# A change to a kernel

A Trainium2 kernel in raw Bass for eight cores. Each change is traced through the code before it is run; then its result is given, and at the end why.

## The inputs

From the reference program:

~~~python
kernel_name = 'mk_prb_d1_jaxref_r8_5e906a'
~~~

The reference program's inputs, by name, type and shape, before any split over the cores:

~~~text
L0_attn_x: float32 [2, 1024, 512]
L0_attn_Wq: float32 [512, 16, 32]
L0_attn_bq: float32 [16, 32]
L0_attn_Wk: float32 [512, 16, 8]
L0_attn_bk: float32 [16, 8]
L0_attn_Wv: float32 [512, 16, 8]
L0_attn_bv: float32 [16, 8]
L0_ffn_w1: float32 [1792, 512]
L0_ffn_w1_scale: float32 [14, 4]
L0_ffn_w3: float32 [1792, 512]
L0_ffn_w3_scale: float32 [14, 4]
L0_ffn_w2: float32 [512, 1792]
L0_ffn_w2_scale: float32 [4, 14]
~~~

## The kernel

This version passes the check below. Parts that the changes do not touch are left out, as marked.

~~~python
from contextlib import ExitStack
import concourse.bass as bass
from concourse import mybir
F32 = mybir.dt.float32
BF16 = mybir.dt.bfloat16
F32R = mybir.dt.float32r
ALU = mybir.AluOpType
ACT = mybir.ActivationFunctionType
AX = mybir.AxisListType
CORES = 8
P = 128
EPS = 1e-5
WARM_UP, WARM_UP_MORE = 3, 9
GATE, UP, DOWN = 0, 1, 2
def fused_block(nc: bass.Bass, x, scales, biases, wq, wkv_all, w_all, out):
    T, E = x.shape
    NBLK, _, MATS, _ = w_all.shape
    KB = E // P
    TILES = T // P
    DH = wkv_all.shape[3]
    REP = wq.shape[2] // DH
    HKV = 8
    D = DH // HKV
    SCALES = MATS * KB
    BANK = 512
    QKV = 3 * DH
    GU_RING, DN_RING, H_RING = 4, 4, 4
    LAST = NBLK - 1
    BIAS_LO = 32
    BY_MATRIX = 3
    assert TILES == 2 and T <= BANK and DH == P and DH * REP == E == BANK and TILES * 2 * DH <= BANK
    assert NBLK * SCALES <= BANK and NBLK == 14 and biases.shape == (BIAS_LO + REP, QKV)
    STEADY = 4
    SCALE_AT = {4: [7], 5: [8, 9], 6: [10], 7: [11], 9: [12], 10: [13]}
    SPLIT_AT = {n: [n + 2] for n in range(4, NBLK - 2)}
    DN_AT = {4: [2, 3]} | {n: [n - 1] for n in range(5, NBLK - 3)} | {NBLK - 3: [NBLK - 4, NBLK - 3], NBLK - 2: [NBLK - 2, LAST]}
    DN_SCALED_BY_ACT = range(2, NBLK)
    DOWN_AT = {4: [0, 1], 5: [2, 3]} | {n: [n - 2] for n in range(6, NBLK)}
    EXP_STEP = 8
    LN_STEPS = ["stats0", "moments0", "less_mean0", "stats1", "moments1", "half", "guess", "square", "newton", "rstd"]
    VALUES_READ = 10
    x_tiles = x.rearrange("(t p) e -> t p e", p=P)
    out_tiles = out.rearrange("(t p) e -> t p e", p=P)
    def upto(blocks, n):
        return sum(b <= n for b in blocks)
    def gu_count(n, m):
        return 2 * n + m + 1 if n < BY_MATRIX else BY_MATRIX + n + 1
    with ExitStack() as ctx:
        def sb(name, shape, dt=F32):
            return ctx.enter_context(nc.sbuf_tensor(name, shape, dt))
        def ps(name, shape):
            return ctx.enter_context(nc.psum_tensor(name, shape, F32))
        def sem(name):
            return ctx.enter_context(nc.semaphore(name))
# ... lines 55 to 68 left out
        wkv = sb("wkv", [P, KB, 2, DH])
        wqkv_hi = sb("wqkv_hi", [P, KB, 3, DH], F32R)
        wqkv_lo = sb("wqkv_lo", [P, KB, 3, DH], F32R)
        scale_row = sb("scale_row", [P, NBLK * SCALES])
        bias_raw = sb("bias_raw", [BIAS_LO + REP, QKV])
        bias_parts = sb("bias_parts", [BIAS_LO + REP, QKV], F32R)
        scale = sb("scale", [P, NBLK, SCALES])
        warm_up = sb("warm_up", [P, BANK], BF16)
        ident = sb("ident", [P, P])
        ones = sb("ones", [P, P])
        ones_r = sb("ones_r", [BIAS_LO + REP, P], F32R)
        query = sb("query", [P, TILES, DH])
# ... lines 81 to 92 left out
        ps_g = ps("ps_g", [P, 2, BANK])
        ps_u = ps("ps_u", [P, 2, BANK])
        ps_y = ps("ps_y", [P, TILES, BANK])
        ps_kv = ps("ps_kv", [P, TILES, 2 * DH])
        ps_scale = ps("ps_scale", [P, BANK])
        KB_HALVES = (slice(0, KB // 2), slice(KB // 2, KB))
        x_turned = [b.rearrange("p (kb t) -> p kb t", t=T) for b in (ps_y[:, 0], ps_u[:, 1])]
        scale_ps = ps_scale[:, 0:NBLK * SCALES].rearrange("p (n s) -> p n s", n=NBLK)
        OUT_PIECES = [(0, slice(0, E), ps_y[:, 0]), (1, slice(0, E // 2), ps_kv[:, 0, 0:E // 2]),
                      (1, slice(E // 2, E), ps_scale[:, 0:E // 2])]
        x_in = [sem(f"x_in{t}") for t in range(TILES)]
        gate_in = [sem(f"gate_in{n}") for n in range(NBLK)]
        up_in = [sem(f"up_in{n}") for n in range(NBLK)]
        dn_in = [sem(f"dn_in{n}") for n in range(NBLK)]
# ... lines 107 to 112 left out
        xhi_act_done, xhi_dve_done, xlo_done, ones_r_set, bias_hi_done, bias_lo_done = (
            sem(s) for s in ("xhi_act_done", "xhi_dve_done", "xlo_done", "ones_r_set", "bias_hi_done", "bias_lo_done"))
        scale_spread, scale_copied = (sem(s) for s in ("scale_spread", "scale_copied"))
        gu_scaled, gu_hi_done, gu_lo_done = (sem(s) for s in ("gu_scaled", "gu_hi_done", "gu_lo_done"))
        dn_scaled_dve, dn_scaled_act, dn_hi_done, dn_lo_done = (
            sem(s) for s in ("dn_scaled_dve", "dn_scaled_act", "dn_hi_done", "dn_lo_done"))
        wkv_hi_done, wkv_lo_done, wq_summed, wq_hi_done, wq_lo_done = (
            sem(s) for s in ("wkv_hi_done", "wkv_lo_done", "wq_summed", "wq_hi_done", "wq_lo_done"))
        g_done, u_done, silu_done, prod_done, hhi_done, hlo_done, y_done, tile_done, most_added, acc_done = (
            sem(s) for s in ("g_done", "u_done", "silu_done", "prod_done", "hhi_done", "hlo_done", "y_done", "tile_done",
                             "most_added", "acc_done"))
        qkv_done, query_moved, kv_moved, att_ops, exp_ready, exp_done = (
            sem(s) for s in ("qkv_done", "query_moved", "kv_moved", "att_ops", "exp_ready", "exp_done"))
        block = ctx.enter_context(nc.Block())
        def by_kb(w):
            return w.rearrange("p (kb n) -> p kb n", kb=KB)
        def scale_operand(scales_of_block, first, count):
            return scales_of_block[:, first:first + count].unsqueeze(2).broadcast_to([P, count, P])
        @block.sync
        def _(sp):
            def load_gate(n):
                sp.dma_start(w_raw[:, n, GATE], w_all[n, :, GATE]).then_inc(gate_in[n], 16)
            def load_up(n):
                sp.dma_start(w_raw[:, n, UP], w_all[n, :, UP]).then_inc(up_in[n], 16)
            def load_down(n):
                sp.dma_start(w_raw[:, n, DOWN], w_all[n, :, DOWN]).then_inc(dn_in[n], 16)
            def load_keys_values(half):
                sp.dma_start(wkv[:, KB_HALVES[half]], wkv_all[:, KB_HALVES[half]]).then_inc(kv_in[half], 16)
            def load_queries(kb):
                sp.dma_start(wq_raw[:, kb], wq[:, kb]).then_inc(q_in[kb], 16)
            for t in range(TILES):
                sp.dma_start(acc[:, t], x_tiles[t]).then_inc(x_in[t], 16)
            load_gate(0)
            load_up(0)
            load_gate(1)
            sp.wait_ge(gate_in[0], 16)
            load_up(1)
            for n in range(2, 4):
                sp.wait_ge(up_in[n - 2], 16)
                load_gate(n)
                sp.wait_ge(gate_in[n - 1], 16)
                load_up(n)
            sp.wait_ge(up_in[2], 16)
            load_keys_values(0)
            sp.wait_ge(gate_in[3], 16)
            load_keys_values(1)
            sp.wait_ge(up_in[3], 16)
            load_queries(0)
            sp.wait_ge(kv_in[0], 16)
            load_queries(1)
# ... lines 163 to 168 left out
            sp.wait_ge(q_in[2], 16)
            load_up(4)
            sp.wait_ge(q_in[3], 16)
            load_down(0)
            sp.wait_ge(gate_in[4], 16)
            load_down(1)
            sp.wait_ge(up_in[4], 16)
            load_gate(5)
            sp.wait_ge(dn_in[1], 16)
            load_up(5)
            sp.wait_ge(gate_in[5], 16)
            load_down(2)
            for n in range(6, NBLK):
                sp.wait_ge(up_in[n - 1], 16)
                load_gate(n)
                sp.wait_ge(dn_in[n - 4], 16)
                load_up(n)
                sp.wait_ge(gate_in[n], 16)
                load_down(n - 3)
            sp.wait_ge(up_in[LAST], 16)
            load_down(LAST - 2)
            sp.wait_ge(dn_in[LAST - 3], 16)
            load_down(LAST - 1)
            sp.wait_ge(dn_in[LAST - 2], 16)
            load_down(LAST)
            for i, (t, cols, _) in enumerate(OUT_PIECES):
                sp.wait_ge(acc_done, i + 1)
                sp.dma_start(out_tiles[t][:, cols], acc[:, t, cols]).then_inc(stored, 16)
            sp.wait_ge(stored, 16 * len(OUT_PIECES))
        @block.tensor
        def _(pe):
            def warm(count):
                for _i in range(count):
                    pe.matmul(ps_g[:, 0, :], warm_up[:, 0:P], warm_up[:], start=True, stop=True)
            def transpose_half(half):
                for t in (1, 0):
                    if t:
                        pe.wait_ge(xn_dve_done, 1)
                    else:
                        pe.wait_ge(xn_act_done, 1)
                    for i in range(KB // 2):
                        kb = KB_HALVES[half].start + i
                        last = pe.transpose(x_turned[half][:, i, t * P:(t + 1) * P], xn[:, t, kb * P:(kb + 1) * P], ident[:])
                last.then_inc(t_done, 1)
            def spread_scales():
                pe.wait_ge(scales_in, 16)
                pe.wait_ge(ones_set, 1)
                pe.matmul(ps_scale[:, 0:NBLK * SCALES], ones[:], scale_row[:], start=True, stop=True
                          ).then_inc(scale_spread, 1)
            def keys_values_queries_of(t):
                return ps_y[:, t, 0:QKV] if t else ps_kv[:].rearrange("p t n -> p (t n)")[:, 0:QKV]
            def spread_biases():
                pe.wait_ge(bias_lo_done, 1)
                for t in range(TILES):
                    pe.matmul(keys_values_queries_of(t), ones_r[:], bias_parts[:], start=True, stop=False)
            def keys_values_queries(t):
                cols = slice(t * P, (t + 1) * P)
                to = keys_values_queries_of(t)
                parts = [(kb, a, w) for a, w in ((xT_hi, wqkv_hi), (xT_lo, wqkv_hi), (xT_hi, wqkv_lo)) for kb in range(KB)]
                for i, (kb, a, w) in enumerate(parts):
                    if i == 0:
                        pe.wait_ge(wkv_hi_done, 1)
                        pe.wait_ge(wq_hi_done, 1)
                    if i == 2 * KB:
                        pe.wait_ge(wkv_lo_done, 1)
                        pe.wait_ge(wq_lo_done, 1)
                    last = pe.matmul(to, a[:, kb, cols], w[:, kb].rearrange("p m n -> p (m n)"), start=False,
                                     stop=(i == len(parts) - 1))
                last.then_inc(qkv_done, 1)
            def first_gate_up():
                for w, xt, m, first, final in ((gu_hi, xT_hi, GATE, True, False), (gu_hi, xT_hi, UP, True, False),
                                               (gu_lo, xT_hi, GATE, False, False), (gu_hi, xT_lo, GATE, False, True),
                                               (gu_hi, xT_lo, UP, False, False), (gu_lo, xT_hi, UP, False, True)):
                    ps_m, done = (ps_g, g_done) if m == GATE else (ps_u, u_done)
                    if first:
                        pe.wait_ge(gu_hi_done, gu_count(0, m))
                    if w is gu_lo:
                        pe.wait_ge(gu_lo_done, gu_count(0, m))
                    if xt is xT_lo and m == GATE:
                        pe.wait_ge(xlo_done, 2)
                    for kb in range(KB):
                        if first and m == GATE and kb == 0:
                            pe.wait_ge(xhi_dve_done, 1)
                        if first and m == GATE and kb == KB // 2:
                            pe.wait_ge(xhi_act_done, 1)
                        last = pe.matmul(ps_m[:, 0, 0:T], w[:, 0, m, kb * P:(kb + 1) * P], xt[:, kb, :],
                                         start=first and kb == 0, stop=final and kb == KB - 1)
                    if final:
                        last.then_inc(done, 1)
            def gate_up(n):
                for m, ps_m, done, freed in ((GATE, ps_g, g_done, silu_done), (UP, ps_u, u_done, hlo_done)):
                    if n >= 2:
                        pe.wait_ge(freed, n - 1)
                    pe.wait_ge(gu_hi_done, gu_count(n, m))
                    parts = [(kb, w, xt) for w, xt in ((gu_hi, xT_hi), (gu_hi, xT_lo), (gu_lo, xT_hi))
                             for kb in range(KB)]
                    for i, (kb, w, xt) in enumerate(parts):
                        if i == 2 * KB:
                            pe.wait_ge(gu_lo_done, gu_count(n, m))
                        last = pe.matmul(ps_m[:, n % 2, 0:T], w[:, n % GU_RING, m, kb * P:(kb + 1) * P], xt[:, kb, :],
                                         start=(i == 0), stop=(i == len(parts) - 1))
                    last.then_inc(done, 1)
            def down_parts(n):
                hi, lo = h_hi[:, n % H_RING], h_lo[:, n % H_RING]
                w_hi, w_lo = dn_hi[:, n % DN_RING], dn_lo[:, n % DN_RING]
                return [(hi, w_hi), (hi, w_lo), (lo, w_hi)]
            def down_tile(n, t, to, cols=slice(0, E), first=False, final=False):
                for i, (h, w) in enumerate(down_parts(n)):
                    last = pe.matmul(to, h[:, t * P:(t + 1) * P], w[:, cols], start=first and i == 0,
                                     stop=final and i == 2)
                return last
            def wait_down(n):
                pe.wait_ge(dn_lo_done, n + 1)
                pe.wait_ge(hlo_done, n + 1)
            def down(n):
                if n == 0:
                    pe.wait_ge(kv_moved, 1)
                wait_down(n)
                for t in range(TILES):
                    last = down_tile(n, t, ps_y[:, t], first=n == 0, final=n == LAST - 2 and t == 1)
                last.then_inc(y_done, 1)
            def last_downs():
                wait_down(LAST - 1)
                pe.wait_ge(att_ops, VALUES_READ)
                pe.wait_ge(gu_scaled, gu_count(LAST, UP))
                for t, cols, to in OUT_PIECES:
                    down_tile(LAST - 1, t, to, cols, first=t == 1)
                    if t == 0:
                        wait_down(LAST)
                    down_tile(LAST, t, to, cols, final=True).then_inc(tile_done, 1)
            pe.wait_ge(warm_up_set, 1)
            warm(WARM_UP)
            spread_scales()
            warm(WARM_UP_MORE)
            pe.wait_ge(ident_set, 1)
            for half in range(2):
                transpose_half(half)
            spread_biases()
            first_gate_up()
            for n in range(1, NBLK):
                gate_up(n)
                if n == 3:
                    for t in range(TILES):
                        keys_values_queries(t)
                for earlier in DOWN_AT.get(n, []):
                    down(earlier)
            last_downs()
        @block.scalar
        def _(act):
            def square_roots():
                act.wait_ge(ln_ops, LN_STEPS.index("moments1") + 1)
                nc.scalar.activation(std[:], mean_var[:, :, 1], ACT.Sqrt, bias=eps[:]).then_inc(sqrt_done, 1)
            def centre():
                act.wait_ge(ln_ops, LN_STEPS.index("less_mean0") + 1)
                nc.scalar.activation(xn[:, 0], acc[:, 0], ACT.Identity, bias=less_mean[:]).then_inc(centred, 1)
            def normalize():
                act.wait_ge(centred, 1)
                act.wait_ge(ln_ops, LN_STEPS.index("rstd") + 1)
                nc.scalar.mul(xn[:, 0], xn[:, 0], rstd[:, 0:1]).then_inc(xn_act_done, 1)
            def key_value_weights_hi():
                act.wait_ge(kv_in[0], 16)
                act.wait_ge(kv_in[1], 16)
                nc.scalar.copy(wqkv_hi[:, :, 0:2], wkv[:]).then_inc(wkv_hi_done, 1)
            def query_weights_hi():
                act.wait_ge(wq_summed, 1)
                nc.scalar.copy(wqkv_hi[:, :, 2], wq_sum[:]).then_inc(wq_hi_done, 1)
            def x_hi(half):
                act.wait_ge(t_done, half + 1)
                nc.scalar.copy(xT_hi[:, KB_HALVES[half]], x_turned[half]).then_inc(xhi_act_done, 1)
            def copy_scales():
                act.wait_ge(scale_spread, 1)
                nc.scalar.copy(scale[:], scale_ps).then_inc(scale_copied, 1)
            def matrix_hi(n, m):
                act.wait_ge(gu_scaled, gu_count(n, m))
                nc.scalar.copy(gu_hi[:, n, m], w_raw[:, n, m]).then_inc(gu_hi_done, 1)
            def gate_up_hi(n):
                act.wait_ge(gu_scaled, gu_count(n, UP))
                if n >= GU_RING:
                    act.wait_ge(u_done, n - GU_RING + 1)
                nc.scalar.copy(gu_hi[:, n % GU_RING], w_raw[:, n, GATE:UP + 1]).then_inc(gu_hi_done, 1)
            def down_scale(n):
                act.wait_ge(dn_in[n], 16)
                for j in range(KB):
                    w = w_raw[:, n, DOWN, j * P:(j + 1) * P]
                    s = DOWN * KB + j
                    last = nc.scalar.mul(w, w, scale[:, n, s:s + 1])
                last.then_inc(dn_scaled_act, 1)
            def down_hi(n):
                if n in DN_SCALED_BY_ACT:
                    act.wait_ge(dn_scaled_act, upto(DN_SCALED_BY_ACT, n))
                else:
                    act.wait_ge(dn_scaled_dve, n + 1)
                if n >= DN_RING:
                    act.wait_ge(y_done, n - DN_RING + 1)
                nc.scalar.copy(dn_hi[:, n % DN_RING], w_raw[:, n, DOWN]).then_inc(dn_hi_done, 1)
            def move_queries_keys_values():
                act.wait_ge(qkv_done, TILES)
                both = ps_kv[:].rearrange("p t n -> p (t n)")
                nc.scalar.copy(query[:, 0], both[:, 2 * DH:QKV]).then_inc(query_moved, 1)
                nc.scalar.copy(query[:, 1], ps_y[:, 1, 2 * DH:QKV]).then_inc(query_moved, 1)
                act.wait_ge(query_moved, TILES)
                nc.scalar.copy(ps_kv[:, 1], ps_y[:, 1, 0:2 * DH]).then_inc(kv_moved, 1)
            def silu(n):
                act.wait_ge(g_done, n + 1)
                if n >= H_RING:
                    act.wait_ge(prod_done, n - H_RING + 1)
                nc.scalar.activation(gate[:, n % H_RING], ps_g[:, n % 2, 0:T], ACT.Silu).then_inc(silu_done, 1)
            def hidden_hi(n):
                act.wait_ge(prod_done, n + 1)
                if n >= H_RING:
                    act.wait_ge(y_done, n - H_RING + 1)
                nc.scalar.copy(h_hi[:, n % H_RING], ps_u[:, n % 2, 0:T]).then_inc(hhi_done, 1)
            act.dma_start(bias_raw[:], biases).then_inc(bias_in, 16)
            act.wait_ge(row_cleared, 1)
            act.dma_start(scale_row[0:1, :], scales).then_inc(scales_in, 16)
            act.wait_ge(eps_set, 1)
            nc.scalar.activation(warm[:, 0:1], eps[:], ACT.Sqrt, bias=eps[:])
            centre()
            copy_scales()
            square_roots()
            normalize()
            matrix_hi(0, GATE)
# ... lines 391 to 395 left out
            silu(0)
            matrix_hi(2, GATE)
            matrix_hi(2, UP)
            hidden_hi(0)
            silu(1)
            gate_up_hi(3)
            hidden_hi(1)
            key_value_weights_hi()
            silu(2)
            query_weights_hi()
            silu(3)
            gate_up_hi(4)
            hidden_hi(2)
            down_hi(0)
            down_hi(1)
            down_scale(2)
            move_queries_keys_values()
            gate_up_hi(5)
            for n in range(STEADY, NBLK):
                silu(n)
                hidden_hi(n - 1)
                if n == EXP_STEP:
                    act.wait_ge(exp_ready, 1)
                    nc.scalar.activation(scores[:], scores[:], ACT.Exp, scale=float(D) ** -0.5).then_inc(exp_done, 1)
                for b in DN_AT.get(n, []):
                    if b > 2:
                        down_scale(b)
                    down_hi(b)
                for later in SPLIT_AT.get(n, []):
                    gate_up_hi(later)
            hidden_hi(LAST)
        @block.gpsimd
        def _(pool):
            def gate_up_lo(n):
                pool.wait_ge(gu_hi_done, gu_count(n, UP))
                nc.gpsimd.tensor_tensor(gu_lo[:, n % GU_RING], w_raw[:, n, GATE:UP + 1],
                                        gu_hi[:, n % GU_RING].bitcast(F32), ALU.subtract).then_inc(gu_lo_done, 1)
            def down_lo(n):
                pool.wait_ge(dn_hi_done, n + 1)
                nc.gpsimd.tensor_tensor(dn_lo[:, n % DN_RING], w_raw[:, n, DOWN], dn_hi[:, n % DN_RING].bitcast(F32),
                                        ALU.subtract).then_inc(dn_lo_done, 1)
            nc.gpsimd.memset(scale_row[:], 0.0).then_inc(row_cleared, 1)
            nc.gpsimd.memset(warm_up[:], 0.0).then_inc(warm_up_set, 1)
            nc.gpsimd.memset(eps[:], EPS).then_inc(eps_set, 1)
            nc.gpsimd.memset(ones[:], 1.0).then_inc(ones_set, 1)
            pool.wait_ge(ones_set, 1)
            nc.gpsimd.affine_select(ident[:], ones[:], pattern=[[-1, P]], base=0, channel_multiplier=1,
                                    compare_op=ALU.is_equal, fill=0.0).then_inc(ident_set, 1)
            nc.gpsimd.tensor_copy(ones_r[:], ones[0:BIAS_LO + REP, :]).then_inc(ones_r_set, 1)
            pool.wait_ge(ones_r_set, 1)
            pool.wait_ge(bias_in, 16)
            nc.gpsimd.tensor_copy(bias_parts[:], bias_raw[:]).then_inc(bias_hi_done, 1)
            pool.wait_ge(bias_hi_done, 1)
            low = bias_parts[BIAS_LO:BIAS_LO + REP]
            nc.gpsimd.tensor_tensor(low, bias_raw[BIAS_LO:BIAS_LO + REP], low.bitcast(F32), ALU.subtract
                                    ).then_inc(bias_lo_done, 1)
            pool.wait_ge(bias_lo_done, 1)
            pool.wait_ge(xn_dve_done, 1)
            for n in range(BY_MATRIX):
                for m in (GATE, UP):
                    pool.wait_ge(gu_hi_done, gu_count(n, m))
                    nc.gpsimd.tensor_tensor(gu_lo[:, n, m], w_raw[:, n, m], gu_hi[:, n, m].bitcast(F32), ALU.subtract
                                            ).then_inc(gu_lo_done, 1)
            gate_up_lo(3)
            pool.wait_ge(wkv_hi_done, 1)
            nc.gpsimd.tensor_tensor(wqkv_lo[:, :, 0:2], wkv[:], wqkv_hi[:, :, 0:2].bitcast(F32), ALU.subtract
                                    ).then_inc(wkv_lo_done, 1)
            gate_up_lo(4)
            down_lo(0)
            down_lo(1)
            gate_up_lo(5)
            for n in range(STEADY, NBLK):
                for b in DN_AT.get(n, []):
                    down_lo(b)
                for later in SPLIT_AT.get(n, []):
                    gate_up_lo(later)
        @block.vector
        def _(dve):
            def layernorm():
                def behind(*steps):
                    dve.wait_ge(ln_ops, max(LN_STEPS.index(step) + 1 for step in steps))
                dve.wait_ge(x_in[0], 16)
                nc.vector.bn_stats(stats[:, 0], acc[:, 0]).then_inc(ln_ops, 1)
# ... lines 479 to 496 left out
            def normalize():
                dve.wait_ge(ln_ops, LN_STEPS.index("rstd") + 1)
                nc.vector.tensor_scalar(xn[:, 1], acc[:, 1], mean_var[:, 1, 0:1], rstd[:, 1:2],
                                        ALU.subtract, ALU.mult).then_inc(xn_dve_done, 1)
            def x_hi(half):
                dve.wait_ge(t_done, half + 1)
                nc.vector.tensor_copy(xT_hi[:, KB_HALVES[half]], x_turned[half]).then_inc(xhi_dve_done, 1)
            def x_lo(half):
                if half:
                    dve.wait_ge(xhi_act_done, 1)
                else:
                    dve.wait_ge(xhi_dve_done, 1)
                kbs = KB_HALVES[half]
                nc.vector.tensor_tensor(xT_lo[:, kbs], x_turned[half], xT_hi[:, kbs].bitcast(F32), ALU.subtract
                                        ).then_inc(xlo_done, 1)
            def scale_matrix(n, m):
                if m == GATE:
                    dve.wait_ge(gate_in[n], 16)
                else:
                    dve.wait_ge(up_in[n], 16)
                if n == 0 and m == GATE:
                    dve.wait_ge(scale_copied, 1)
                w = by_kb(w_raw[:, n, m])
                nc.vector.tensor_tensor(w, w, scale_operand(scale_ps[:, n], m * KB, KB), ALU.mult
                                        ).then_inc(gu_scaled, 1)
            def scale_gate_up(n):
                dve.wait_ge(gate_in[n], 16)
                dve.wait_ge(up_in[n], 16)
                w = w_raw[:, n, GATE:UP + 1].rearrange("p m (kb n) -> p (m kb) n", kb=KB)
                nc.vector.tensor_tensor(w, w, scale_operand(scale_ps[:, n], 0, 2 * KB), ALU.mult).then_inc(gu_scaled, 1)
            def scale_down(n):
                dve.wait_ge(dn_in[n], 16)
                w = by_kb(w_raw[:, n, DOWN])
                nc.vector.tensor_tensor(w, w, scale_operand(scale_ps[:, n], DOWN * KB, KB), ALU.mult
                                        ).then_inc(dn_scaled_dve, 1)
            def hidden_product(n):
                dve.wait_ge(silu_done, n + 1)
                dve.wait_ge(u_done, n + 1)
                up = ps_u[:, n % 2, 0:T]
                nc.vector.tensor_tensor(up, gate[:, n % H_RING], up, ALU.mult).then_inc(prod_done, 1)
            def hidden_lo(n):
                dve.wait_ge(hhi_done, n + 1)
                if n >= H_RING:
                    dve.wait_ge(y_done, n - H_RING + 1)
                nc.vector.tensor_tensor(h_lo[:, n % H_RING], ps_u[:, n % 2, 0:T], h_hi[:, n % H_RING].bitcast(F32),
                                        ALU.subtract).then_inc(hlo_done, 1)
            def sum_query_weights():
                for kb in range(KB):
                    dve.wait_ge(q_in[kb], 16)
                nc.vector.tensor_reduce(wq_sum[:], wq_raw[:].rearrange("p kb (n r) -> p kb n r", r=REP), AX.X,
                                        ALU.add).then_inc(wq_summed, 1)
            def query_weights_lo():
                dve.wait_ge(wq_hi_done, 1)
                nc.vector.tensor_tensor(wqkv_lo[:, :, 2], wq_sum[:], wqkv_hi[:, :, 2].bitcast(F32), ALU.subtract
                                        ).then_inc(wq_lo_done, 1)
            att = [0]
            def att_op(ins):
                att[0] += 1
                ins.then_inc(att_ops, 1)
            def att_wait():
                dve.wait_ge(att_ops, att[0])
            deh = products.rearrange("p (d e h) -> p d e h", d=D, e=D)
            dhe = products.rearrange("p (d h e) -> p d h e", d=D, h=HKV)
            def key_products(t):
                if t == 0:
                    dve.wait_ge(kv_moved, 1)
                else:
                    att_wait()
                q = query[:, t].rearrange("p (d h) -> p d h", d=D)
                k = ps_kv[:, t, 0:DH].rearrange("p (e h) -> p e h", e=D)
                att_op(nc.vector.tensor_tensor(deh, q.unsqueeze(2).broadcast_to([P, D, D, HKV]),
                                               k.unsqueeze(1).broadcast_to([P, D, D, HKV]), ALU.mult))
            def score_sums(t):
                att_wait()
                att_op(nc.vector.tensor_reduce(scores[:, t], deh, AX.X, ALU.add))
            def subtract_top():
                att_wait()
                att_op(nc.vector.tensor_reduce(top[:], scores[:], AX.X, ALU.max))
                att_wait()
                nc.vector.tensor_tensor(scores[:], scores[:], top[:].unsqueeze(3).broadcast_to([P, TILES, D, D]),
                                        ALU.subtract).then_inc(exp_ready, 1)
            def softmax_total():
                dve.wait_ge(exp_done, 1)
                att_op(nc.vector.tensor_reduce(total[:], scores[:], AX.X, ALU.add))
                att_wait()
                att_op(nc.vector.reciprocal(total[:], total[:]))
            def value_products(t):
                att_wait()
                v = ps_kv[:, t, DH:2 * DH].rearrange("p (e h) -> p h e", e=D)
                att_op(nc.vector.tensor_tensor(dhe, scores[:, t].unsqueeze(2).broadcast_to([P, D, HKV, D]),
                                               v.unsqueeze(1).broadcast_to([P, D, HKV, D]), ALU.mult))
            def value_sums(t):
                att_wait()
                att_op(nc.vector.tensor_reduce(att_out[:, t].rearrange("p (d h) -> p d h", d=D), dhe, AX.X, ALU.add))
            def add_attention():
                att_wait()
                o = att_out[:].rearrange("p t (d h) -> p t d h", d=D)
                att_op(nc.vector.tensor_tensor(o, o, total[:].unsqueeze(3).broadcast_to([P, TILES, D, HKV]), ALU.mult))
                att_wait()
                a = acc[:].rearrange("p t (n r) -> p t n r", r=REP)
                att_op(nc.vector.tensor_tensor(a, a, att_out[:].unsqueeze(3).broadcast_to([P, TILES, DH, REP]),
                                               ALU.add))
# ... lines 599 to 616 left out
            for n, m in ((1, GATE), (1, UP), (2, GATE), (2, UP)):
                scale_matrix(n, m)
            hidden_product(0)
            scale_gate_up(3)
            hidden_lo(0)
            hidden_product(1)
            hidden_lo(1)
            sum_query_weights()
            scale_gate_up(4)
            query_weights_lo()
            hidden_product(2)
            hidden_lo(2)
            hidden_product(3)
            scale_down(0)
            scale_down(1)
            scale_gate_up(5)
            scale_gate_up(6)
            key_products(0)
            for n in range(STEADY, NBLK):
                hidden_lo(n - 1)
                hidden_product(n)
# ... lines 638 to 642 left out
            att_wait()
            dve.wait_ge(y_done, LAST - 1)
            nc.vector.tensor_tensor(acc[:, 1], acc[:, 1], ps_y[:, 1], ALU.add).then_inc(most_added, 1)
            for i, (t, cols, summed) in enumerate(OUT_PIECES):
# ... lines 647 to 650 left out
def kernel(L0_attn_x, L0_attn_Wq, L0_attn_bq, L0_attn_Wk, L0_attn_bk, L0_attn_Wv, L0_attn_bv,
# ... lines 652 to 655 left out
    def rows_first(w):
        n, k = w.shape
        return w.reshape(n // P, P, k // P, P).transpose(0, 3, 2, 1).reshape(n // P, P, k)
    def k_blocks(w):
        w = np.asarray(w)
        return w.reshape(w.shape[0] // P, P, -1).transpose(1, 0, 2)
    x = np.asarray(L0_attn_x)
    x_parts = x.reshape(CORES, -1, x.shape[-1])
    w1, w3, w2 = (np.asarray(w) for w in (L0_ffn_w1, L0_ffn_w3, L0_ffn_w2))
    inter, dim = w1.shape
    w_all = np.stack([rows_first(w1), rows_first(w3), w2.T.reshape(inter // P, P, dim)], axis=2)
    scales = np.concatenate([np.asarray(L0_ffn_w1_scale), np.asarray(L0_ffn_w3_scale),
                             np.asarray(L0_ffn_w2_scale).T], axis=1)
    bq, bk, bv = (np.asarray(b).reshape(-1) for b in (L0_attn_bq, L0_attn_bk, L0_attn_bv))
    kv = bk.size
    biases = np.zeros((32 + bq.size // kv, 3 * kv), np.float32)
# ... lines 672 to 681 left out
    args = [nc.dram_tensor(name, a.shape, mybir.dt.from_np(a.dtype), kind="ExternalInput").ap()
            for name, a in in_maps[0].items()]
    out = nc.dram_tensor("out", x_parts[0].shape, F32, kind="ExternalOutput").ap()
# ... lines 685 to 688 left out
~~~

## The check

Each version is built for the chip and then run in the instruction-level simulator with its race detector on. The run must end, and the outputs must be finite and agree with the reference within bounds. A version can fail by a data race, a semaphore race, a deadlock, NaN or inf, wrong values, a read of memory that it has not written, or a refusal by the build. The simulator fills memory that was never written with NaN and refuses most reads of bytes that still belong to an earlier tile. The race detector takes semaphore waits and drains, with what follows from them, as order. Queue order serves between TensorE's matmuls and transposes, except in the row-tile case below; on another engine it does not order a compute instruction's write after an earlier compute instruction's read, whatever the distance. It also counts as data races, when nothing orders them, two engines on one PSUM bank and 32-partition quadrant, reads included; two matmuls from different row tiles of one tiling mode into one bank and quadrant; and two Pool instructions in which different Q7 cores both read or both write the same 16 partitions, the cores being counted from each operand's start partition. A wait on an engine's compute instruction covers its earlier compute instructions. Most reads of SBUF or PSUM bytes last written under another tensor's name are refused, padding included.

## Change 1, to the kernel above

~~~diff
--- before.py
+++ after.py
@@ -27,15 +27,15 @@
     GU_RING, DN_RING, H_RING = 4, 4, 4
     LAST = NBLK - 1
     BIAS_LO = 32
-    BY_MATRIX = 3
+    BY_MATRIX = 4
     assert TILES == 2 and T <= BANK and DH == P and DH * REP == E == BANK and TILES * 2 * DH <= BANK
     assert NBLK * SCALES <= BANK and NBLK == 14 and biases.shape == (BIAS_LO + REP, QKV)
     STEADY = 4
-    SCALE_AT = {4: [7], 5: [8, 9], 6: [10], 7: [11], 9: [12], 10: [13]}
+    SCALE_AT = {n: [n + 3] for n in range(4, NBLK - 3)}
     SPLIT_AT = {n: [n + 2] for n in range(4, NBLK - 2)}
-    DN_AT = {4: [2, 3]} | {n: [n - 1] for n in range(5, NBLK - 3)} | {NBLK - 3: [NBLK - 4, NBLK - 3], NBLK - 2: [NBLK - 2, LAST]}
+    DN_AT = {n: [n - 1] for n in range(4, NBLK - 3)} | {NBLK - 3: [NBLK - 4, NBLK - 3], NBLK - 2: [NBLK - 2, LAST]}
     DN_SCALED_BY_ACT = range(2, NBLK)
-    DOWN_AT = {4: [0, 1], 5: [2, 3]} | {n: [n - 2] for n in range(6, NBLK)}
+    DOWN_AT = {n: [n - 2] for n in range(2, NBLK)}
     EXP_STEP = 8
     LN_STEPS = ["stats0", "moments0", "less_mean0", "stats1", "moments1", "half", "guess", "square", "newton", "rstd"]
     VALUES_READ = 10
@@ -147,16 +147,23 @@
             load_gate(1)
             sp.wait_ge(gate_in[0], 16)
             load_up(1)
-            for n in range(2, 4):
-                sp.wait_ge(up_in[n - 2], 16)
-                load_gate(n)
-                sp.wait_ge(gate_in[n - 1], 16)
-                load_up(n)
+            sp.wait_ge(up_in[0], 16)
+            load_gate(2)
+            sp.wait_ge(gate_in[1], 16)
+            load_up(2)
+            sp.wait_ge(up_in[1], 16)
+            load_down(0)
+            sp.wait_ge(gate_in[2], 16)
+            load_gate(3)
             sp.wait_ge(up_in[2], 16)
+            load_up(3)
+            sp.wait_ge(dn_in[0], 16)
+            load_down(1)
+            sp.wait_ge(gate_in[3], 16)
             load_keys_values(0)
-            sp.wait_ge(gate_in[3], 16)
+            sp.wait_ge(up_in[3], 16)
             load_keys_values(1)
-            sp.wait_ge(up_in[3], 16)
+            sp.wait_ge(dn_in[1], 16)
             load_queries(0)
             sp.wait_ge(kv_in[0], 16)
             load_queries(1)
@@ -169,25 +176,22 @@
             sp.wait_ge(q_in[2], 16)
             load_up(4)
             sp.wait_ge(q_in[3], 16)
-            load_down(0)
-            sp.wait_ge(gate_in[4], 16)
-            load_down(1)
-            sp.wait_ge(up_in[4], 16)
-            load_gate(5)
-            sp.wait_ge(dn_in[1], 16)
-            load_up(5)
-            sp.wait_ge(gate_in[5], 16)
             load_down(2)
-            for n in range(6, NBLK):
+            for n in range(5, 8):
+                sp.wait_ge(gate_in[n - 1], 16)
+                load_gate(n)
+                sp.wait_ge(up_in[n - 1], 16)
+                load_up(n)
+                sp.wait_ge(dn_in[n - 3], 16)
+                load_down(n - 2)
+            for n in range(8, NBLK):
                 sp.wait_ge(up_in[n - 1], 16)
                 load_gate(n)
-                sp.wait_ge(dn_in[n - 4], 16)
+                sp.wait_ge(dn_in[n - 3], 16)
                 load_up(n)
                 sp.wait_ge(gate_in[n], 16)
-                load_down(n - 3)
+                load_down(n - 2)
             sp.wait_ge(up_in[LAST], 16)
-            load_down(LAST - 2)
-            sp.wait_ge(dn_in[LAST - 3], 16)
             load_down(LAST - 1)
             sp.wait_ge(dn_in[LAST - 2], 16)
             load_down(LAST)
@@ -216,11 +220,9 @@
                 pe.matmul(ps_scale[:, 0:NBLK * SCALES], ones[:], scale_row[:], start=True, stop=True
                           ).then_inc(scale_spread, 1)
             def keys_values_queries_of(t):
-                return ps_y[:, t, 0:QKV] if t else ps_kv[:].rearrange("p t n -> p (t n)")[:, 0:QKV]
-            def spread_biases():
-                pe.wait_ge(bias_lo_done, 1)
-                for t in range(TILES):
-                    pe.matmul(keys_values_queries_of(t), ones_r[:], bias_parts[:], start=True, stop=False)
+                return ps_g[:, 1, 0:QKV] if t else ps_kv[:].rearrange("p t n -> p (t n)")[:, 0:QKV]
+            def spread_biases(t):
+                pe.matmul(keys_values_queries_of(t), ones_r[:], bias_parts[:], start=True, stop=False)
             def keys_values_queries(t):
                 cols = slice(t * P, (t + 1) * P)
                 to = keys_values_queries_of(t)
@@ -271,18 +273,20 @@
             def down_parts(n):
                 hi, lo = h_hi[:, n % H_RING], h_lo[:, n % H_RING]
                 w_hi, w_lo = dn_hi[:, n % DN_RING], dn_lo[:, n % DN_RING]
-                return [(hi, w_hi), (hi, w_lo), (lo, w_hi)]
+                return [(hi, w_hi), (lo, w_hi), (hi, w_lo)]
             def down_tile(n, t, to, cols=slice(0, E), first=False, final=False):
                 for i, (h, w) in enumerate(down_parts(n)):
+                    if i == 1:
+                        pe.wait_ge(hlo_done, n + 1)
+                    if i == 2:
+                        pe.wait_ge(dn_lo_done, n + 1)
                     last = pe.matmul(to, h[:, t * P:(t + 1) * P], w[:, cols], start=first and i == 0,
                                      stop=final and i == 2)
                 return last
             def wait_down(n):
-                pe.wait_ge(dn_lo_done, n + 1)
-                pe.wait_ge(hlo_done, n + 1)
+                pe.wait_ge(dn_hi_done, n + 1)
+                pe.wait_ge(hhi_done, n + 1)
             def down(n):
-                if n == 0:
-                    pe.wait_ge(kv_moved, 1)
                 wait_down(n)
                 for t in range(TILES):
                     last = down_tile(n, t, ps_y[:, t], first=n == 0, final=n == LAST - 2 and t == 1)
@@ -303,15 +307,20 @@
             pe.wait_ge(ident_set, 1)
             for half in range(2):
                 transpose_half(half)
-            spread_biases()
+            pe.wait_ge(bias_lo_done, 1)
+            spread_biases(0)
             first_gate_up()
             for n in range(1, NBLK):
                 gate_up(n)
-                if n == 3:
-                    for t in range(TILES):
-                        keys_values_queries(t)
                 for earlier in DOWN_AT.get(n, []):
                     down(earlier)
+                if n == 3:
+                    keys_values_queries(0)
+                    pe.wait_ge(silu_done, n + 1)
+                    spread_biases(1)
+                    keys_values_queries(1)
+                if n == 4:
+                    pe.wait_ge(kv_moved, 1)
             last_downs()
         @block.scalar
         def _(act):
@@ -365,9 +374,9 @@
                 act.wait_ge(qkv_done, TILES)
                 both = ps_kv[:].rearrange("p t n -> p (t n)")
                 nc.scalar.copy(query[:, 0], both[:, 2 * DH:QKV]).then_inc(query_moved, 1)
-                nc.scalar.copy(query[:, 1], ps_y[:, 1, 2 * DH:QKV]).then_inc(query_moved, 1)
+                nc.scalar.copy(query[:, 1], ps_g[:, 1, 2 * DH:QKV]).then_inc(query_moved, 1)
                 act.wait_ge(query_moved, TILES)
-                nc.scalar.copy(ps_kv[:, 1], ps_y[:, 1, 0:2 * DH]).then_inc(kv_moved, 1)
+                nc.scalar.copy(ps_kv[:, 1], ps_g[:, 1, 0:2 * DH]).then_inc(kv_moved, 1)
             def silu(n):
                 act.wait_ge(g_done, n + 1)
                 if n >= H_RING:
@@ -397,20 +406,22 @@
             matrix_hi(2, GATE)
             matrix_hi(2, UP)
             hidden_hi(0)
+            down_hi(0)
             silu(1)
-            gate_up_hi(3)
+            matrix_hi(3, GATE)
+            matrix_hi(3, UP)
             hidden_hi(1)
+            down_hi(1)
+            silu(2)
             key_value_weights_hi()
-            silu(2)
+            hidden_hi(2)
             query_weights_hi()
             silu(3)
             gate_up_hi(4)
-            hidden_hi(2)
-            down_hi(0)
-            down_hi(1)
             down_scale(2)
+            down_hi(2)
+            gate_up_hi(5)
             move_queries_keys_values()
-            gate_up_hi(5)
             for n in range(STEADY, NBLK):
                 silu(n)
                 hidden_hi(n - 1)
@@ -418,8 +429,7 @@
                     act.wait_ge(exp_ready, 1)
                     nc.scalar.activation(scores[:], scores[:], ACT.Exp, scale=float(D) ** -0.5).then_inc(exp_done, 1)
                 for b in DN_AT.get(n, []):
-                    if b > 2:
-                        down_scale(b)
+                    down_scale(b)
                     down_hi(b)
                 for later in SPLIT_AT.get(n, []):
                     gate_up_hi(later)
@@ -456,13 +466,13 @@
                     pool.wait_ge(gu_hi_done, gu_count(n, m))
                     nc.gpsimd.tensor_tensor(gu_lo[:, n, m], w_raw[:, n, m], gu_hi[:, n, m].bitcast(F32), ALU.subtract
                                             ).then_inc(gu_lo_done, 1)
-            gate_up_lo(3)
+                if n >= 2:
+                    down_lo(n - 2)
             pool.wait_ge(wkv_hi_done, 1)
             nc.gpsimd.tensor_tensor(wqkv_lo[:, :, 0:2], wkv[:], wqkv_hi[:, :, 0:2].bitcast(F32), ALU.subtract
                                     ).then_inc(wkv_lo_done, 1)
             gate_up_lo(4)
-            down_lo(0)
-            down_lo(1)
+            down_lo(2)
             gate_up_lo(5)
             for n in range(STEADY, NBLK):
                 for b in DN_AT.get(n, []):
@@ -617,21 +627,22 @@
             for n, m in ((1, GATE), (1, UP), (2, GATE), (2, UP)):
                 scale_matrix(n, m)
             hidden_product(0)
-            scale_gate_up(3)
+            scale_down(0)
+            scale_matrix(3, GATE)
             hidden_lo(0)
+            scale_matrix(3, UP)
+            scale_down(1)
             hidden_product(1)
             hidden_lo(1)
-            sum_query_weights()
-            scale_gate_up(4)
-            query_weights_lo()
             hidden_product(2)
             hidden_lo(2)
+            sum_query_weights()
+            query_weights_lo()
+            scale_gate_up(4)
             hidden_product(3)
-            scale_down(0)
-            scale_down(1)
             scale_gate_up(5)
+            key_products(0)
             scale_gate_up(6)
-            key_products(0)
             for n in range(STEADY, NBLK):
                 hidden_lo(n - 1)
                 hidden_product(n)
~~~

### Trace

1. Hunks in order.
- Constants: `BY_MATRIX` becomes 4, changing `gu_count`. `SCALE_AT` becomes {4:[7], …, 10:[13]}. `DN_AT` starts with 4:[3]. `DOWN_AT` is n:[n-2] from n=2.
- SP: downs 0 and 1 are loaded early; the later loads are re-sequenced over `gate_in`, `up_in`, `dn_in`.
- PE: tile 1's queries/keys/values move from `ps_y[:,1]` to `ps_g[:,1]`, and the bias spread is split per tile. `down_tile` waits for its parts, order hi·hi, lo·hi, hi·lo. `kv_moved` is waited at the end of n=4.
- ACT: the move reads `ps_g[:,1]`; block 3 is split by matrix; `down_hi` 0–2 come earlier.
- Pool: `down_lo(0)` and `down_lo(1)` move inside the matrix loop, and `down_lo(2)` follows `gate_up_lo(4)`.
- DVE: `scale_down(0)`, `scale_down(1)`, block 3 by matrix, and the hidden and query work are reordered.

2. Counts of `gu_scaled`. `gu_count(3,GATE)`=7, `gu_count(3,UP)`=8, `gu_count(4,·)`=9, `gu_count(5,·)`=10, `gu_count(13,·)`=18. DVE gives 6 by block 2, then 7 and 8 from `scale_matrix(3,·)`, then one each for 4..13, total 18. That meets `last_downs`' `gu_count(LAST, UP)`. ACT's hi order is 3G, 3U, 4, 5, then `SPLIT_AT` 6..13. Pool's is 0..3 by matrix, then 4, 5, 6... Both match. Slot 3 is inside the ring of four.

3. Down coverage. ACT does 0, 1, 2, then 3 at n=4, …, 9 at 10, 10 and 11 at 11, 12 and 13 at 12: each once, in order. `dn_scaled_act` is 1 for block 2 and 2 for block 3, as `upto` asks; the removed `if b > 2` is vacuous because b starts at 3. PE does 0 at n=2 through 11 at n=13, giving `y_done`=12=LAST-1, which DVE awaits. Blocks 12 and 13 belong to `last_downs`.

4. SP. Downs loaded: 0, 1, 2; n=5..7 gives 3, 4, 5; n=8..13 gives 6..11; then 12 and 13. `dn_in[n-3]` at n=8 is `dn_in[5]`, issued at n=7; at n=13 it is `dn_in[10]`, issued at n=12. The tail's `dn_in[LAST - 2]` is block 11, issued. `gate_in[4]` at n=5 refers to a load in the omitted stretch before `load_up(4)`, which the old visible code also awaited. Each load has its own semaphore, so no shared-count race arises. These SP waits depend only on DMA.

5. Does `down(0)` overwrite live transposed x in `ps_y[:,0]`? It comes after `first_gate_up`, which waits `xhi_dve_done`, `xhi_act_done` and `xlo_done` 2, so every printed reader has finished. `ps_y[:,1]` no longer holds projections, so the removed `kv_moved` wait at n==0 has nothing left to protect there.

6. Bank `ps_g[:,1]`. Its last reader before reuse is `silu(3)`; `pe.wait_ge(silu_done, n + 1)` with n=3 waits for 4 before `spread_biases(1)`. The bias matmul has `start=True` and the projection matmuls `start=False`. By the Trainium skill's PSUM page, `first_mm` clears the bits of that bank and quadrants; no other group is open there. Width 384 fits 512. `gate_up(4)` uses bank 0. The next writer is `gate_up(5)`, after `pe.wait_ge(kv_moved, 1)`. `kv_moved` follows both query copies, so all three ACT reads are covered. `silu(4)` reads bank 0 only.

7. Bank `ps_kv`. Its bias group starts before `first_gate_up`, after `bias_lo_done`, and nothing else writes there until `keys_values_queries(0)`. ACT reads columns 256:384, waits `query_moved` 2, then overwrites 256:512; this WAR is ordered. DVE `key_products(0)` waits `kv_moved`. `last_downs` waits `att_ops` before reuse.

8. Can the new early order deadlock? Engine by engine:
- DVE: `hidden_product(0)`, `scale_down(0)`, `scale_matrix(3,GATE)`, then `hidden_lo(0)` needing `hhi_done` 1. ACT does `hidden_hi(0)` before `down_hi(0)`, so both proceed.
- ACT `matrix_hi(3,UP)` needs `gu_scaled` 8, after `hidden_lo(0)`: available. ACT `hidden_hi(1)` needs `hidden_product(1)`, which needs `silu(1)`, already earlier on ACT, and `u_done` 2.
- PE `gate_up(2)` UP needs `hlo_done` 1. `down(0)` needs `dn_lo_done` 1; Pool reaches it after its block 2 splits, before block 3.
- PE `gate_up(3)` needs `hlo_done` 2 and `gu_lo_done` 8; neither needs later PE work. Pool then waits `dn_hi_done` 2, given before `silu(2)`. `down(1)` follows.

9. Next stretch. ACT `hidden_hi(2)` precedes `query_weights_hi`; DVE `hidden_lo(2)` precedes `sum_query_weights`, so there is no cycle. `silu(3)` needs `gate_up(3)`, independent of projections. PE's projections need `wkv_lo_done`, after Pool's `down_lo(1)`, and `wq_lo_done` from DVE. ACT `gate_up_hi(5)` before the move needs `gu_scaled` 10; DVE does `scale_gate_up(5)` before blocking in `key_products(0)`. `hidden_product(3)` needs `silu_done` 4 and `u_done` 4, both available. PE at n=4 needs `dn_hi_done` 3, `dn_lo_done` 3, and `gu_hi_done`/`gu_lo_done` 9; all precede the move or do not need it. ACT then gets `qkv_done` 2 and raises `kv_moved`.

10. Could moving `scale_gate_up(6)` behind `key_products(0)` close a cycle? ACT needs it in step 4, after the move, so no.

11. Middle trip n=8. ACT `gate_up_hi(10)` needs block 10, scaled at DVE step 7; `u_done`≥7 is old. `down_hi(7)` needs `y_done`≥4, given by PE n=5. Last trips: `down_hi(11)` needs 8 (PE n=9); `down_hi(12)` needs 9; `down_hi(13)` needs 10 (PE n=11). The lines holding the attention steps are omitted; their exact order is unseen.

12. Is moving the waits in `down_tile` safe? `wait_down` covers `h_hi` and `dn_hi`; i==1 waits `hlo_done` before `h_lo`; i==2 waits `dn_lo_done` before `dn_lo`. `y_done` comes after both, so slot reuse still covers Pool's and DVE's hi readers: `down_hi(4)` at `y_done` 1 implies `dn_lo_done` 1; `hidden_hi(4)` implies `hlo_done` 1. In `last_downs` the first of OUT_PIECES waits for both blocks, covering the others.

13. Other same-engine hazards. ACT's `down_scale(2)` reads `scale`, written by ACT; it has passed `gu_scaled` waits whose DVE producer waited `scale_copied`. Its in-place writes precede `down_hi(2)`, which waits `dn_scaled_act` 1. `gate_up_hi(4)` overwrites slot 0 after `u_done` 1; that PE group had waited `gu_lo_done` 2, covering Pool's reads.

14. PSUM engine conflicts on `ps_u`: product, hi and lo are chained by `prod_done`, `hhi_done` and `hlo_done`, and PE reuses a bank after `hlo_done` n-1. The DVE reorder alters no link. `ps_scale` is read by DVE alone after `scale_copied`, until `gu_scaled` 18.

15. Weighing: no fault was found. The riskiest new access is the projection in `ps_g[:, 1]`; `silu_done` 4 closes its entry and `kv_moved` 1 its exit before `gate_up(5)`. What remains uncertain is the omitted lines. The forecast is a pass.

Verdict before the run: it passes the check (chance of passing: 90 in 100).

### Result

The version passed the check.

## Why change 1 passed

A near version failed with a data race:

~~~text
PsumBankConflict: PSUM bank conflict (core 0): PE WRITE(ps_qkv) and the earlier DVE READ(ps_qkv) both use PSUM bank 7, partitions 0-31, and nothing orders them: the earlier instruction is DVE instruction #12 and engine PE is only synchronized with DVE instructions through #11.
Prior Instruction I-1177 : DVE TensorTensor wait:S[scale_spread]>=1 out=[dt.float32@w_raw_set:[[21504, 128], [1, 512]]] in=[dt.float32@w_raw_set:[[21504, 128], [1, 512]], dt.float32@ps_qkv_set+896:[[1024, 128], [1, 4], [0, 128]]] op=AluOpType.mult  update:S[gu_scaled]++1
[cut]
~~~

From that version to this one (the hunks that bear on the fault; 15 others are left out):

~~~diff
--- before.py
+++ after.py
@@ -94,11 +94,11 @@
         ps_u = ps("ps_u", [P, 2, BANK])
         ps_y = ps("ps_y", [P, TILES, BANK])
-        ps_qkv = ps("ps_qkv", [P, TILES, BANK])
+        ps_kv = ps("ps_kv", [P, TILES, 2 * DH])
+        ps_scale = ps("ps_scale", [P, BANK])
         KB_HALVES = (slice(0, KB // 2), slice(KB // 2, KB))
         x_turned = [b.rearrange("p (kb t) -> p kb t", t=T) for b in (ps_y[:, 0], ps_u[:, 1])]
-        dn_scale_ps = ps_qkv[:, 0, QKV:QKV + NBLK * KB].rearrange("p (n s) -> p n s", n=NBLK)
-        gu_scale_ps = ps_qkv[:, 1, QKV:QKV + NBLK * GU_SCALES].rearrange("p (n s) -> p n s", n=NBLK)
-        OUT_PIECES = [(0, slice(0, E), ps_y[:, 0]), (1, slice(0, E // 2), ps_qkv[:, 0, 0:E // 2]),
-                      (1, slice(E // 2, E), ps_qkv[:, 1, 0:E // 2])]
+        scale_ps = ps_scale[:, 0:NBLK * SCALES].rearrange("p (n s) -> p n s", n=NBLK)
+        OUT_PIECES = [(0, slice(0, E), ps_y[:, 0]), (1, slice(0, E // 2), ps_kv[:, 0, 0:E // 2]),
+                      (1, slice(E // 2, E), ps_scale[:, 0:E // 2])]
         x_in = [sem(f"x_in{t}") for t in range(TILES)]
         gate_in = [sem(f"gate_in{n}") for n in range(NBLK)]
@@ -218,14 +218,13 @@
                 pe.wait_ge(scales_in, 16)
                 pe.wait_ge(ones_set, 1)
-                split = NBLK * GU_SCALES
-                pe.matmul(ps_qkv[:, 1, QKV:QKV + split], ones[:], scale_row[:, 0:split], start=True, stop=True)
-                pe.matmul(ps_qkv[:, 0, QKV:QKV + NBLK * KB], ones[:], scale_row[:, split:], start=True, stop=True
+                pe.matmul(ps_scale[:, 0:NBLK * SCALES], ones[:], scale_row[:], start=True, stop=True
                           ).then_inc(scale_spread, 1)
-            def spread_biases():
-                pe.wait_ge(bias_lo_done, 1)
-                for t in range(TILES):
-                    pe.matmul(ps_qkv[:, t, 0:QKV], ones_r[:], bias_parts[:], start=True, stop=False)
+            def keys_values_queries_of(t):
+                return ps_g[:, 1, 0:QKV] if t else ps_kv[:].rearrange("p t n -> p (t n)")[:, 0:QKV]
+            def spread_biases(t):
+                pe.matmul(keys_values_queries_of(t), ones_r[:], bias_parts[:], start=True, stop=False)
             def keys_values_queries(t):
                 cols = slice(t * P, (t + 1) * P)
+                to = keys_values_queries_of(t)
                 parts = [(kb, a, w) for a, w in ((xT_hi, wqkv_hi), (xT_lo, wqkv_hi), (xT_hi, wqkv_lo)) for kb in range(KB)]
                 for i, (kb, a, w) in enumerate(parts):
@@ -296,4 +295,5 @@
                 wait_down(LAST - 1)
                 pe.wait_ge(att_ops, VALUES_READ)
+                pe.wait_ge(gu_scaled, gu_count(LAST, UP))
                 for t, cols, to in OUT_PIECES:
                     down_tile(LAST - 1, t, to, cols, first=t == 1)
@@ -308,5 +308,6 @@
             for half in range(2):
                 transpose_half(half)
-            spread_biases()
+            pe.wait_ge(bias_lo_done, 1)
+            spread_biases(0)
             first_gate_up()
             for n in range(1, NBLK):
@@ -315,6 +316,10 @@
                     down(earlier)
                 if n == 3:
-                    for t in range(TILES):
-                        keys_values_queries(t)
+                    keys_values_queries(0)
+                    pe.wait_ge(silu_done, n + 1)
+                    spread_biases(1)
+                    keys_values_queries(1)
+                if n == 4:
+                    pe.wait_ge(kv_moved, 1)
             last_downs()
         @block.scalar
@@ -517,7 +526,7 @@
                     dve.wait_ge(up_in[n], 16)
                 if n == 0 and m == GATE:
-                    dve.wait_ge(scale_spread, 1)
+                    dve.wait_ge(scale_copied, 1)
                 w = by_kb(w_raw[:, n, m])
-                nc.vector.tensor_tensor(w, w, scale_operand(gu_scale_ps[:, n], m * KB, KB), ALU.mult
+                nc.vector.tensor_tensor(w, w, scale_operand(scale_ps[:, n], m * KB, KB), ALU.mult
                                         ).then_inc(gu_scaled, 1)
             def scale_gate_up(n):
~~~

The riskiest places are the PSUM banks that change use. In the near version `gu_scale_ps` lay in `ps_qkv[:, 1, QKV:...]`, beside tile 1's projection columns. Its message gives DVE #12 reading `ps_qkv_set+896` after `scale_spread`. 896 = 512 + 384, so this is the gate scale of block 0. PE was ordered only through DVE #11. The writer's line is cut; likely it is the bias matmul of `spread_biases` with t = 1, which waited only for `bias_lo_done`. The columns are disjoint, but the rule, in the check and on the Trainium skill's PSUM page, goes by bank and 32-partition quadrant.

Here the scales have their own bank, `ps_scale`. DVE's first read waits for `scale_copied`, which keeps it off ACT's read. PE rewrites the bank only after `pe.wait_ge(gu_scaled, gu_count(LAST, UP))`, count 18, the last of DVE's scale reads.

Tile 1's projection now goes to `ps_g[:, 1, 0:QKV]`. Its entry is `pe.wait_ge(silu_done, n + 1)`, count 4, after `silu(3)` has read that bank. Its exit is `pe.wait_ge(kv_moved, 1)` before `gate_up(5)` writes there. Without either wait the same kind of conflict could arise (not run).

On a chip. No chip run of this version is shown, and a pass in the simulator leaves that open.

The trace in hindsight. The forecast was right. Step 6 decided it, with steps 7 and 14 closing `ps_kv` and `ps_scale`. Recounted: `gu_count(13, UP)` = 4 + 13 + 1 = 18, downs 0 to 11 give `y_done` 12, and `down_hi(7)` needs `y_done` 4, given at PE n=5. Step 2's first counts rest on left-out lines that scale block 0 and split blocks 0 and 1; step 4 leans on the unseen `load_gate(4)`, and step 11 on the unseen attention order. The pass settles those three doubts for the simulator.

To carry over. When a PSUM result moves to another bank, list every engine that still reads or writes any column of that bank and quadrant, and find the semaphore wait, or other order that the check takes, that puts the new write after those accesses and the bank's next accesses by other engines after the new readers.
